# A change to a kernel

A Trainium2 kernel in Tile for eight cores. Each change is traced through the code before it is run; then its result is given, and at the end why.

## The reference

~~~python
import numpy as np
import jax
import jax.numpy as jnp
def _softmax(x, axis=-1):
    return jax.nn.softmax(x, axis=axis)
def _gelu(x):
    return jax.nn.gelu(x, approximate=True)
def _silu(x):
    return jax.nn.silu(x)
def _sigmoid(x):
    return jax.nn.sigmoid(x)
def _layernorm(x, axis=-1, eps=1e-5):
    m = jnp.mean(x, axis=axis, keepdims=True)
    v = jnp.var(x, axis=axis, keepdims=True)
    return (x - m) / jnp.sqrt(v + eps)
def _scatter_add(tgt, idx, src, axis=0):
    return tgt.at[idx].add(src)
def _segment_sum(src, seg, n):
    return jax.ops.segment_sum(src, seg, n)
kernel_name = 'mk_adj_resnorm_d2_adj_128_ea44a4'
def setup_float32(seed: int = 0):
    np.random.seed(seed)
    _w = jnp.asarray
    def _rec_inputs():
        import jax
        import jax.numpy as jnp
        _gk = jax.random.key(0)
        x = -0.000929 + 1 * jax.random.normal(jax.random.fold_in(_gk, 1), (8192, 128), jnp.float32)
        _w = (1.0 + jnp.arange(8192, dtype=jnp.float32)) ** -0.5
        _w = _w / _w.mean()
        _pij = jnp.clip(0.000976562 * _w[:, None] * _w[None, :], 0.0, 1.0)
        _a = jax.random.uniform(jax.random.fold_in(_gk, 2), (8192, 8192)) < _pij
        _a = jnp.logical_or(_a, jnp.swapaxes(_a, -1, -2))
        _a = jnp.logical_or(_a, jnp.eye(8192, dtype=bool))
        _af = _a.astype(jnp.float32)
        _af = _af * jax.random.uniform(jax.random.fold_in(_gk, 3), (8192, 8192), jnp.float32, 0.05, 5.41998)
        adj = _af
        return x, adj
    x, adj = _rec_inputs()
    def _L0_gnn_setup():
        import jax, jax.numpy as jnp
        import numpy as np
        IN_F, OUT_F = (128, 128)
        R, LEV, N = (2, 2, 8192)
        JD = (R - 1) * LEV + 1
        key = jax.random.key(0)
        ks = jax.random.split(key, 7)
        x = jax.random.normal(ks[0], (N, IN_F), dtype=jnp.float32)
        d_list = jax.random.uniform(ks[1], (JD, N), dtype=jnp.float32)
        U = jax.random.normal(ks[2], (N, N), dtype=jnp.float32)
        Vt = jax.random.normal(ks[3], (N, N), dtype=jnp.float32)
        bound = float(np.sqrt(6.0 / (IN_F + OUT_F)))
        weight = jax.random.uniform(ks[4], (IN_F, OUT_F), dtype=jnp.float32, minval=-bound, maxval=bound)
        filt = jax.random.uniform(ks[5], (JD, N), dtype=jnp.float32, minval=0.9, maxval=1.1)
        bias = jnp.zeros((OUT_F,), dtype=jnp.float32)
        return {'x': x, 'd_list': d_list, 'U': U, 'Vt': Vt, 'weight': weight, 'filt': filt, 'bias': bias}
    _L0_gnn_all = _L0_gnn_setup()
    _L0_gnn_in = {k: v for k, v in _L0_gnn_all.items() if k in ('d_list', 'weight', 'filt', 'bias', )}
    del _L0_gnn_all
    def _L1_gnn_setup():
        import jax, jax.numpy as jnp
        import numpy as np
        N, E, D = (8192, 8192, 128)
        key = jax.random.key(0)
        k1, k2 = jax.random.split(key)
        X = jax.random.normal(k1, (N, D), dtype=jnp.float32)
        H = jax.random.uniform(k2, (N, E), dtype=jnp.float32)
        return {'X': X, 'H': H}
    _L1_gnn_all = _L1_gnn_setup()
    _L1_gnn_in = {k: v for k, v in _L1_gnn_all.items() if k in ()}
    del _L1_gnn_all
    return {
        "x": x,
        "adj": adj,
        "L0_gnn_d_list": _L0_gnn_in["d_list"],
        "L0_gnn_weight": _L0_gnn_in["weight"],
        "L0_gnn_filt": _L0_gnn_in["filt"],
        "L0_gnn_bias": _L0_gnn_in["bias"],
    }
def reference_float32(x, adj, L0_gnn_d_list, L0_gnn_weight, L0_gnn_filt, L0_gnn_bias):
    import jax
    import jax.numpy as jnp
    def _L0_gnn_ref(x, d_list, U, Vt, weight, filt, bias):
        import jax, jax.numpy as jnp
        import numpy as np
        IN_F, OUT_F = (128, 128)
        R, LEV, N = (2, 2, 8192)
        JD = (R - 1) * LEV + 1
        xw = x @ weight
        Vxw = Vt @ xw
        scale = jnp.sum(d_list * filt * d_list, axis=0)
        out = U @ (scale[:, None] * Vxw)
        return out + bias
    def _L1_gnn_ref(X, H):
        import jax, jax.numpy as jnp
        import numpy as np
        N, E, D = (8192, 8192, 128)
        msg = jnp.matmul(H.T, X)
        inv_deg = 1.0 / H.sum(axis=0)
        inv_deg = jnp.where(jnp.isinf(inv_deg), 0.0, inv_deg)
        return msg * inv_deg[:, None]
    x = _layernorm(x + _L0_gnn_ref(x, L0_gnn_d_list, adj, adj, L0_gnn_weight, L0_gnn_filt, L0_gnn_bias), axis=-1)
    x = _layernorm(x + _L1_gnn_ref(x, adj), axis=-1)
    return x
_drawn_inputs = setup_float32
def setup_float32(seed=0):
    import zlib
    import numpy as np
    out = dict(_drawn_inputs(seed))
    spreads = {'L0_gnn_bias': (0.0, 0.1)}
    factors = {}
    for name, (base, spread) in spreads.items():
        noise = np.random.default_rng([zlib.crc32(name.encode()), seed]).standard_normal(out[name].shape)
        drawn = base * np.exp(spread * noise) if base else spread * noise
        out[name] = jnp.asarray(drawn.astype(out[name].dtype))
    for name, factor in factors.items():
        out[name] = (out[name] * factor).astype(out[name].dtype)
    return out
def setup_inputs():
    return {k: jnp.asarray(v).astype(jnp.bfloat16) for k, v in setup_float32(0).items()}
def reference(**inputs):
    out = reference_float32(**{k: v.astype(jnp.float32) for k, v in inputs.items()})
    return jax.tree.map(lambda v: v.astype(jnp.bfloat16), out)
~~~

## The kernel

This version passes the check below.

~~~python
import contextlib
import concourse.bass as bass
import concourse.tile as tile
from concourse import mybir
from concourse.replica_groups import get_cc_xor_peer_info
BF = mybir.dt.bfloat16
F32 = mybir.dt.float32
ALU = mybir.AluOpType
ACTF = mybir.ActivationFunctionType
GROUPS = [list(range(8))]
P = 128
KB = 1024
EPS = 1e-5
PEO = {mybir.EngineType.PE}
def input_shard_spec():
    ax = ("core_a", "core_b", "hbm")
    return {
        "x": (ax, None),
        "L0_gnn_d_list": (None, ax),
        "L0_gnn_filt": (None, ax),
    }
def kernel(tc, ins, outs):
    nc = tc.nc
    x, adj = ins["x"], ins["adj"]
    dl, fl = ins["L0_gnn_d_list"], ins["L0_gnn_filt"]
    w, bias = ins["L0_gnn_weight"], ins["L0_gnn_bias"]
    out = outs[0]
    sync_dep = mybir.DependencyInfo(mybir.DependencyClass.Sync, mybir.DependencyReason.DATA)
    with (
        tc.sbuf_pool(name="big", bufs=1) as big,
        tc.sbuf_pool(name="small", bufs=1) as sm,
        tc.psum_pool(name="ps", bufs=1) as pp,
    ):
        at = [big.tile([P, 32, P, 2], BF, name=f"at{k}", offset=16 * KB * k) for k in range(8)]
        xt = [big.tile([P, 8, 256], BF, name=f"xt{c}", offset=128 * KB + 4 * KB * c) for c in range(4)]
        NST = 5
        STG = 144 * KB
        z = [big.tile([P, 8, P], BF, name=f"z{k}", offset=164 * KB + 2 * KB * k) for k in range(8)]
        h = [big.tile([P, 8, 4, 130], BF, name=f"h{g}", offset=180 * KB + g * 8320) for g in range(2)]
        zl = [sm.tile([P, P], BF, name=f"zl{k}", tag="zl", bufs=2) for k in range(8)]
        hl = [sm.tile([P, 4, 130], BF, name=f"hl{g}") for g in range(2)]
        yt = [sm.tile([P, P], BF, name=f"yt{k}") for k in range(2)]
        wt = sm.tile([P, P], BF, name="wt")
        ones = sm.tile([1, P], BF, name="ones")
        zeros = sm.tile([1, P], BF, name="zeros")
        sT = sm.tile([P, 8], F32, name="sT")
        one3 = sm.tile([3, 1], F32, name="one3")
        xb = sm.tile([P, 8, P], F32, name="xb")
        epst = sm.tile([P, 1], F32, name="epst")
        warm = sm.tile([P, 1], F32, name="warm")
        LATE = 112 * KB
        dd = big.tile([3, 1024], BF, name="dd", offset=LATE)
        ff = big.tile([3, 1024], BF, name="ff", offset=LATE + 2 * KB)
        s3 = big.tile([3, 1024], F32, name="s3", offset=LATE + 3 * KB + 1024)
        bt = big.tile([1, P], BF, name="bt", offset=LATE + 8 * KB)
        bsb = big.tile([P, P], F32, name="bsb", offset=LATE + 8 * KB + 512)
        xo = big.tile([P, 4, 256], BF, name="xo", offset=LATE + 9 * KB)
        nc.scalar.dma_start(out=xo[:], in_=x[:, :].rearrange("(c p e) f -> p c (e f)", c=4, e=2))
        st0 = big.tile([P, 2048], BF, name="st0", offset=STG)
        for arm in tc.SwitchCoreId([mybir.EngineType.SP], n=128):
            r0 = 1024 * (arm.logical % 8)
            for d in (0, 2):
                nc.sync.dma_start(out=st0[32 * d : 32 * d + 64], in_=adj[r0 : r0 + 64, 2048 * d : 2048 * d + 4096].rearrange("(q e) (d j) -> e d q j", e=2, d=2)[0])
        nc.scalar.dma_start(out=dd[:], in_=dl[:, :])
        nc.scalar.dma_start(out=ff[:], in_=fl[:, :])
        nc.scalar.dma_start(out=wt[:], in_=w[:, :])
        nc.scalar.dma_start(out=bt[:], in_=bias[:].unsqueeze(0))
        pid = nc.sync.partition_id()
        apid = nc.scalar.partition_id()
        arow = adj[bass.ds(pid * 1024, 1024), :].rearrange("(c s q e) (d j) -> c e s d q j", c=4, s=4, q=32, e=2, d=4)
        acol = adj[:, bass.ds(pid * 1024, 1024)].rearrange("(r c p e) j -> c e p r j", r=8, c=4, p=P, e=2)
        ov = out[:, :].rearrange("(r c p e) f -> c p r (e f)", r=8, c=4, p=P, e=2)
        rows = []
        def throttle(d, q, n):
            if len(q) >= n:
                tc.add_manual_dep(d.ins, q[-n].ins.name, sync_dep, reason="throttle")
            q.append(d)
        def load_chunk(k):
            for c in range(4):
                if (k, c) == (0, 0):
                    nc.vector.tensor_tensor(s3[:], dd[:], ff[:], ALU.mult)
                    nc.vector.tensor_tensor(s3[:], s3[:], dd[:], ALU.mult)
                n = 4 * k + c
                st = big.tile([P, 2048], BF, name=f"st{n}", offset=STG + 4 * KB * (n % NST)) if n else st0
                for d in (0, 2) if n else ():
                    throttle(nc.sync.dma_start(out=st[32 * d : 32 * d + 64], in_=arow[k // 2, k % 2, c, d : d + 2]), rows, 4)
                nc.vector.transpose(
                    at[k][:].rearrange("p m i e -> p m (i e)").bitcast(F32)[:, :, 32 * c : 32 * c + 32],
                    st[:].bitcast(F32).rearrange("p (a m q) -> p m a q", a=2, q=16),
                )
        first = contextlib.ExitStack()
        cc = first.enter_context(tc.collective(replica_groups=GROUPS, shared_outs=[t[:] for t in xt + z], sems=12))
        with tc.manual_schedule(engines={mybir.EngineType.Pool}):
            nc.gpsimd.memset(epst[:], EPS)
            nc.gpsimd.memset(one3[:], 1.0)
            nc.gpsimd.memset(ones[:], 1.0)
            nc.gpsimd.memset(zeros[:], 0.0)
            for g in range(2):
                nc.gpsimd.memset(hl[g][:, :, 128:130], 1.0)
        wsb = big.tile([P, P], BF, name="wsb", offset=LATE + 14 * KB)
        nc.vector.memset(wsb[:], 0.0)
        order = contextlib.ExitStack()
        order.enter_context(tc.manual_schedule(engines=PEO | {mybir.EngineType.DVE}))
        load_chunk(0)
        def to_all(cc, pieces, sem, acquire):
            for arm in tc.SwitchCoreId([mybir.EngineType.Pool]):
                near, far = [], []
                for d in range(8):
                    to = get_cc_xor_peer_info(arm.logical, d, node_id_4=arm.node_id_4)
                    if to.peer_dma_mask == 0xFFFF:
                        near.append(to)
                    else:
                        far.append(to)
                        mask = to.peer_dma_mask
                def send(peers, engines):
                    moves = []
                    for src, dst in pieces:
                        ends = [bass.Dst(dst(arm.logical % 8), rid=to.peer_routing_id, pnc=to.peer_pid, write_sem=sem.sem) for to in peers]
                        moves.append(([src], ends))
                    return bass.RemoteDMATransfer(pieces=moves, dma_engine_mask=engines)
                cc.remote_dma_fused([send(far, mask), send(near, 0xFFFF ^ mask)])
                cc.wait_inc(sem, 64, acquire=[acquire])
        def spread(dst, src):
            return [(src[16 * a : 16 * a + 16], lambda r, a=a: dst[16 * r : 16 * r + 16, a]) for a in range(8)]
        for c in range(3):
            cc.remote_dma_broadcast_einops(xt[c][:], xo[:, c], remote_sem=cc.sems[8 + c], repeat="R (a q) f -> S (R q) a f", sizes={"q": 16})
            cc.wait_inc(cc.sems[8 + c], 16, acquire=[xt[c][:]])
        to_all(cc, spread(xt[3], xo[:, 3]), cc.sems[11], xt[3][:])
        ps2 = [pp.tile([P, 4, P], F32, name=f"ps2_{g}") for g in range(2)]
        py2 = pp.tile([P, 2, 512], F32, name="py2", tag="py", bufs=1)
        invs = [sm.tile([P, 2], F32, name=f"inv{g}") for g in range(4)]
        for t in invs:
            nc.gpsimd.memset(t[:], 0.0)
        ps3 = []
        def new_ps3(g):
            t = pp.tile([P, 2, 129], F32, name=f"ps3_{g}", tag=("py" if g == 3 else f"ps3_{g}"), bufs=1)
            nc.tensor.matmul(t[:].rearrange("p a b -> p (a b)"), zeros[:], zeros[:, 0:1].to_broadcast([1, 258]), start=True, stop=False, skip_group_check=True)
            ps3.append(t)
        def stage1(k, i, w=64):
            py = py2[:, k % 2, 0:P]
            for n in range(64):
                nc.tensor.matmul(
                    py[:, i : i + w],
                    xt[n // 16][:, n % 16 // 2, 128 * (n % 2) : 128 * (n % 2) + 128],
                    at[k][:, n // 2, i : i + w, n % 2],
                    start=(n == 0),
                    stop=(n == 63),
                )
            if i + w == P:
                nc.scalar.copy(yt[k % 2][:], py)
        last_zl = [None]
        def zmat(k, cc):
            pz = pp.tile([P, P], F32, name=f"pz{k}", tag="pz", bufs=1)
            nc.tensor.matmul(pz[:], yt[k % 2][:], wt[:], start=True, stop=True)
            last_zl[0] = nc.scalar.activation(zl[k][:], pz[:], ACTF.Copy, scale=sT[:, k : k + 1])
            to_all(cc, spread(z[k], zl[k]), cc.sems[k], z[k][:])
        def unit2(i, kz):
            for a in range(8):
                nc.tensor.matmul(
                    ps2[i // 4][:, i % 4, :],
                    at[i][:, 8 * (kz // 2) + a, :, kz % 2],
                    z[kz][:, a, :],
                    start=False,
                    stop=(kz == 7 and a == 7),
                    skip_group_check=True,
                )
        nc.scalar.activation(warm[:], epst[:], ACTF.Abs_reciprocal_sqrt)
        for k in range(1, 7):
            load_chunk(k)
        def warm_up(n):
            for i in range(n):
                nc.tensor.matmul(py2[:, 1], wsb[:], wsb[:, 0:1].to_broadcast([P, 512]), start=True, stop=True)
        warm_up(19)
        for g in range(3):
            new_ps3(g)
        for g in range(2):
            nc.tensor.matmul(ps2[g][:].rearrange("p a b -> p (a b)"), zeros[:], zeros[:, 0:1].to_broadcast([1, 512]), start=True, stop=False, skip_group_check=True)
        psT = pp.tile([P, 8], F32, name="psT", tag="pz", bufs=1)
        for k in range(8):
            o = 256 * (k // 2) + k % 2
            nc.tensor.matmul(psT[:, k : k + 1], s3[:, o : o + 255 : 2], one3[:], start=True, stop=True)
        nc.scalar.copy(sT[:], psT[:])
        warm_up(6)
        todo = []
        def units(n):
            todo.sort(key=lambda t: (t[0] // 4, t[1], t[0]))
            for u in todo[:n]:
                unit2(*u)
            del todo[:n]
        plan = [(0, 0, 0), (0, 1, 1), (0, 1, 3), (0, 1, 4), (1, 1, 3), (1, 1, 3), (1, 1, 3), (2, 1, 0)]
        for k in range(8):
            if k == 4:
                load_chunk(7)
            stage1(k, 0)
            units(plan[k][0])
            stage1(k, 64)
            todo += [(k, j) for j in range(k - 1)]
            if k == 1:
                todo += [(0, 0)]
            units(plan[k][1])
            zmat(k, cc)
            if k:
                todo += [(i, k - 1) for i in range(k + 1) if (i, k) != (0, 1)]
            units(plan[k][2])
            if k == 2:
                pb = pp.tile([P, P], F32, name="pb", tag="pz", bufs=1)
                nc.tensor.matmul(pb[:], ones[:], bt[:], start=True, stop=True)
                nc.scalar.copy(bsb[:], pb[:])
                nc.gpsimd.tensor_tensor(xb[:], xo[:].rearrange("p c (e f) -> p (c e) f", e=2), bsb[:].unsqueeze(1).to_broadcast([P, 8, P]), ALU.add)
        n0 = sum(1 for u in todo if u[0] < 4) + 8
        todo = todo[:n0] + [(i, 7) for i in range(4)] + todo[n0:] + [(i, 7) for i in range(4, 8)]
        for u in todo:
            unit2(*u)
        first.close()
        soff = [144 * KB, 128 * KB] + [16 * KB * k for k in range(6)]
        slab = {}
        def load_slab(k, r0, nr, c0, nc_, off):
            t = big.tile([P, nr, nc_], BF, name=f"slab{k}_{r0}_{c0}", offset=off)
            d = nc.sync.dma_start(out=t[:], in_=acol[k // 2, k % 2][:, r0 : r0 + nr, c0 : c0 + nc_])
            throttle(d, rows, 4)
            for r in range(nr):
                for blk in range(c0 // 128, (c0 + nc_) // 128):
                    cl = 256 * (blk // 2) - c0 + blk % 2
                    slab[k, r0 + r, blk] = t[:, r, cl : cl + 255 : 2]
        for k in range(6):
            step = 1 if k < 2 else 2
            for r in range(0, 8, step):
                r = (r + 4) % 8 if k == 0 else r
                load_slab(k, r, step, 0, 1024, soff[k] + 2 * KB * r)
        for g in range(4):
            for k in (6, 7):
                for r, n in {(6, 3): ((0, 4), (4, 4)), (7, 3): ((0, 4), (4, 3), (7, 1))}.get((k, g), ((0, 8),)):
                    load_slab(k, r, n, 256 * g, 256, soff[k] + 4 * KB * g + 512 * r)
        t1 = [big.tile([P, 4, P], F32, name=f"t1_{g}", offset=160 * KB + 2 * KB * g) for g in range(2)]
        h32 = [big.tile([P, 4, P], F32, name=f"h32_{g}", offset=LATE + 2 * KB * g) for g in range(2)]
        def ln(t, n, dst, nm):
            st6 = sm.tile([P, n, 6], F32, name=f"st6{nm}")
            mv = sm.tile([P, n, 2], F32, name=f"mv{nm}")
            rs = sm.tile([P, n], F32, name=f"rs{nm}")
            for q in range(n):
                nc.vector.bn_stats(st6[:, q, :], t[:, q, :])
            for q in range(n):
                nc.vector.bn_aggr(mv[:, q, :], st6[:, q, :])
            nc.scalar.activation(rs[:], mv[:, :, 1], ACTF.Abs_reciprocal_sqrt, bias=epst[:, 0:1])
            for q in range(n):
                nc.vector.tensor_scalar(dst(q), t[:, q, :], mv[:, q, 0:1], rs[:, q : q + 1], ALU.subtract, ALU.mult)
            return mv, rs
        with tc.collective(replica_groups=GROUPS, shared_outs=[t[:] for t in h], sems=2) as cc:
            norm = []
            for g in range(2):
                nc.vector.tensor_tensor(t1[g][:], ps2[g][:], xb[:, 4 * g : 4 * g + 4, :], ALU.add)
                mv, rs = ln(t1[g], 4, lambda q: hl[g][:, q, 0:128], f"a{g}")
                cc.remote_dma_broadcast_einops(h[g][:].rearrange("p r k f -> p r (k f)"), hl[g][:].rearrange("p k f -> p (k f)"), remote_sem=cc.sems[g], repeat="R p f -> S p R f")
                cc.wait_inc(cc.sems[g], 16, acquire=[h[g][:]])
                norm.append((mv, rs))
            for g, (mv, rs) in enumerate(norm):
                for q in range(4):
                    nc.gpsimd.tensor_scalar(h32[g][:, q, :], t1[g][:, q, :], mv[:, q, 0:1], rs[:, q : q + 1], ALU.subtract, ALU.mult)
        y = [big.tile([P, 2, P], F32, name=f"y{g}", offset=LATE + 8 * KB + KB * g) for g in range(4)]
        ob = [big.tile([P, 2, P], BF, name=f"ob{g}", offset=LATE + 12 * KB + 512 * g) for g in range(4)]
        og = [big.tile([P, 8, 256], BF, name=f"og{g}", offset=96 * KB + 4 * KB * g) for g in range(4)]
        with tc.collective(replica_groups=GROUPS, shared_outs=[t[:] for t in og], sems=4) as cc:
            new_ps3(3)
            def kt3(k, r, blks):
                for blk in blks:
                    nc.tensor.matmul(
                        ps3[blk // 2][:, blk % 2, :],
                        slab[k, r, blk],
                        h[k // 4][:, r, k % 4, 0:129],
                        start=False,
                        stop=(k == 7 and r == 7),
                        skip_group_check=True,
                    )
            kr = [(k, r) for k in range(8) for r in range(8)]
            whole = 44
            for k, r in kr[:whole]:
                kt3(k, r, range(8))
            rest = [(g, k, r) for g in range(4) for k, r in kr[whole:]]
            early = [u for u in rest if u[0] == 3 and u[1] < 6]
            rest = [u for u in rest if u not in early]
            at2 = rest.index((2, 7, 0))
            for g, k, r in rest[:at2] + early + rest[at2:]:
                kt3(k, r, (2 * g, 2 * g + 1))
            order.enter_context(tc.manual_schedule(engines={mybir.EngineType.Activation}))
            st6 = [[sm.tile([P, 6], F32, name=f"st6y{g}{q}") for q in range(2)] for g in range(4)]
            mv = [[sm.tile([P, 2], F32, name=f"mvy{g}{q}") for q in range(2)] for g in range(4)]
            rs = [[sm.tile([P, 1], F32, name=f"rsy{g}{q}") for q in range(2)] for g in range(4)]
            fin = [sm.tile([P, 2], mybir.dt.int32, name=f"fin{g}") for g in range(4)]
            rec = [sm.tile([P, 2], F32, name=f"rec{g}") for g in range(4)]
            def degrees(g):
                nc.vector.reciprocal(rec[g][:], ps3[g][:, :, 128])
                nc.vector.tensor_scalar(fin[g][:], rec[g][:], 0.0, 0.0, ALU.mult, ALU.is_equal)
                nc.vector.copy_predicated(invs[g][:], fin[g][:], rec[g][:])
            for g in range(4):
                degrees(g)
                yy = [y[g][:, q, :] for q in range(2)]
                oo = [ob[g][:, q, :] for q in range(2)]
                for q in range(2):
                    nc.vector.scalar_tensor_tensor(
                        yy[q], ps3[g][:, q, 0:128], invs[g][:, q : q + 1], h32[g // 2][:, 2 * (g % 2) + q, :], ALU.mult, ALU.add
                    )
                for q in range(2):
                    nc.vector.bn_stats(st6[g][q][:], yy[q])
                for q in range(2):
                    nc.vector.bn_aggr(mv[g][q][:], st6[g][q][:])
                    nc.scalar.activation(rs[g][q][:], mv[g][q][:, 1:2], ACTF.Abs_reciprocal_sqrt, bias=epst[:, 0:1])
                for q in range(2):
                    nc.vector.tensor_scalar(oo[q], yy[q], mv[g][q][:, 0:1], rs[g][q][:], ALU.subtract, ALU.mult)
                nc.scalar.dma_start(out=ov[g][:, 0], in_=ob[g][:].rearrange("p a f -> p (a f)"), cond=apid == 0)
            for arm in tc.SwitchCoreId([mybir.EngineType.Pool]):
                rank = arm.logical % 8
                to = get_cc_xor_peer_info(arm.logical, rank, node_id_4=arm.node_id_4)
                if rank:
                    for g, q, n in ((0, 0, 2), (1, 0, 2), (2, 0, 2), (3, 0, 1), (3, 1, 1)):
                        cc.remote_dma(
                            og[g][:, rank, 128 * q : 128 * q + 128 * n],
                            ob[g][:, q : q + n].rearrange("p a f -> p (a f)"),
                            remote_sem=cc.sems[g],
                            pid=to.peer_pid,
                            routing_id=to.peer_routing_id,
                            dma_engine_mask=to.peer_dma_mask,
                        )
                else:
                    cc.wait_entry_barrier(synchronizes=[t[:] for t in og])
                    n = sum(get_cc_xor_peer_info(arm.logical + r, r, node_id_4=arm.node_id_4).peer_dma_mask.bit_count() for r in range(1, 8))
                    for g in range(4):
                        cc.wait_inc(cc.sems[g], n if g < 3 else 2 * n, acquire=[og[g][:]])
            for g in range(4):
                nc.sync.dma_start(out=ov[g][:, 1:8], in_=og[g][:, 1:8], cond=pid == 0)
        order.close()
~~~

## The check

Each version is built for the chip and then run in the instruction-level simulator with its race detector on. The run must end, and the outputs must be finite and agree with the reference within bounds. A version can fail by a data race, a semaphore race, a deadlock, NaN or inf, wrong values, a read of memory that it has not written, or a refusal by the build. The simulator fills memory that was never written with NaN and refuses most reads of bytes that still belong to an earlier tile. Tile gives a tile its slot at its first write; tiles of one tag take their slots in the order in which the code first writes them, while other ready work may be reordered; a deadlock over slots is found when the kernel is built.

## Change 1, to the kernel above

~~~diff
--- before.py
+++ after.py
@@ -122,10 +122,11 @@
                 cc.wait_inc(sem, 64, acquire=[acquire])
         def spread(dst, src):
             return [(src[16 * a : 16 * a + 16], lambda r, a=a: dst[16 * r : 16 * r + 16, a]) for a in range(8)]
-        for c in range(3):
+        for c in range(2):
             cc.remote_dma_broadcast_einops(xt[c][:], xo[:, c], remote_sem=cc.sems[8 + c], repeat="R (a q) f -> S (R q) a f", sizes={"q": 16})
             cc.wait_inc(cc.sems[8 + c], 16, acquire=[xt[c][:]])
-        to_all(cc, spread(xt[3], xo[:, 3]), cc.sems[11], xt[3][:])
+        for c in (2, 3):
+            to_all(cc, spread(xt[c], xo[:, c]), cc.sems[8 + c], xt[c][:])
         ps2 = [pp.tile([P, 4, P], F32, name=f"ps2_{g}") for g in range(2)]
         py2 = pp.tile([P, 2, 512], F32, name="py2", tag="py", bufs=1)
         invs = [sm.tile([P, 2], F32, name=f"inv{g}") for g in range(4)]
@@ -136,17 +137,18 @@
             t = pp.tile([P, 2, 129], F32, name=f"ps3_{g}", tag=("py" if g == 3 else f"ps3_{g}"), bufs=1)
             nc.tensor.matmul(t[:].rearrange("p a b -> p (a b)"), zeros[:], zeros[:, 0:1].to_broadcast([1, 258]), start=True, stop=False, skip_group_check=True)
             ps3.append(t)
-        def stage1(k, i, w=64):
+        def stage1(k, i, w=64, n0=0, n1=64):
             py = py2[:, k % 2, 0:P]
-            for n in range(64):
+            for n in range(n0, n1):
                 nc.tensor.matmul(
                     py[:, i : i + w],
                     xt[n // 16][:, n % 16 // 2, 128 * (n % 2) : 128 * (n % 2) + 128],
                     at[k][:, n // 2, i : i + w, n % 2],
-                    start=(n == 0),
+                    start=(n == 0 and k > 0),
                     stop=(n == 63),
+                    skip_group_check=True,
                 )
-            if i + w == P:
+            if i + w == P and n1 == 64:
                 nc.scalar.copy(yt[k % 2][:], py)
         last_zl = [None]
         def zmat(k, cc):
@@ -180,7 +182,7 @@
             o = 256 * (k // 2) + k % 2
             nc.tensor.matmul(psT[:, k : k + 1], s3[:, o : o + 255 : 2], one3[:], start=True, stop=True)
         nc.scalar.copy(sT[:], psT[:])
-        warm_up(6)
+        warm_up(14)
         todo = []
         def units(n):
             todo.sort(key=lambda t: (t[0] // 4, t[1], t[0]))
@@ -191,9 +193,15 @@
         for k in range(8):
             if k == 4:
                 load_chunk(7)
-            stage1(k, 0)
-            units(plan[k][0])
-            stage1(k, 64)
+            if k == 0:
+                nc.tensor.matmul(py2[:, 0, 0:P], zeros[:], zeros[:, 0:1].to_broadcast([1, P]), start=True, stop=False, skip_group_check=True)
+                for n in ((0, 32), (32, 48), (48, 64)):
+                    stage1(k, 0, 64, *n)
+                    stage1(k, 64, 64, *n)
+            else:
+                stage1(k, 0)
+                units(plan[k][0])
+                stage1(k, 64)
             todo += [(k, j) for j in range(k - 1)]
             if k == 1:
                 todo += [(0, 0)]
~~~

### Trace

1. The hunks in order.
 - Hunk 1: the broadcast loop shrinks from c = 0, 1, 2 to c = 0, 1. Slab c = 2 joins c = 3 in `to_all(cc, spread(xt[c], xo[:, c]), cc.sems[8 + c], xt[c][:])`. This touches xt[2], xo[:, 2], semaphore 10 and the Pool queue.
 - Hunk 2: `stage1` gains `n0`, `n1`, `start=(n == 0 and k > 0)`, `skip_group_check=True`, and a copy guarded by `n1 == 64`. This touches py2, xt, at and yt.
 - Hunk 3: `warm_up(6)` becomes `warm_up(14)`, on py2 bank 1 and wsb.
 - Hunk 4: for k = 0, a zero matmul opens py2[:, 0, 0:128], then n runs in three ranges alternating over two column halves. Other k keep the old order. `units(plan[0][0])` is dropped for k = 0.

2. Layout of xt[2]. The broadcast put `R (a q) f` at `S (R q) a f` with q = 16: source partition 16a+q of rank R lands at partition 16R+q, index a. `spread` gives pieces `src[16 * a : 16 * a + 16]` to `dst[16 * r : 16 * r + 16, a]`, r being `arm.logical % 8` of the sender. For rank 3, a = 5: source partitions 80..95 go to partitions 48..63, index 5, which is the place the einops gives. Eight ranks times eight a fill 128 partitions by 8 by 256, so xt[2] is written completely. Is the late-bound `c` a danger? The lambda binds `a=a` and takes `dst` as a parameter of `spread`, called anew for each c, so no variable of the outer loop leaks.

3. Semaphore 10. The broadcast waited for 16; `to_all` waits with `cc.wait_inc(sem, 64, acquire=[acquire])`. Which count is due? The increments come from two fused transfers per sender, one with the far mask and one with `0xFFFF ^ mask`. The transfer's shape (8 pieces of 16 partitions, 512-byte rows, eight peers, same masks) is that of c = 3, whose constant is 64 in the passing code, and the count rests on peers and masks, not on c. Does anything else increment 10? z uses `cc.sems[k]` with 0..7, the broadcasts now use 8 and 9, and c = 3 uses 11. Twelve are declared. In this collective each semaphore is incremented by one stream alone, so no wait here can be met by another stream's increments. This also respects the Trainium skill's DMA page, which warns that two DMAs in flight sharing one semaphore can satisfy a wait early.

4. Could consecutive sends stop all cores? If the c = 2 wait holds Pool before the c = 3 send, every core has already issued c = 2 by then: its send precedes its wait in the same arm. The data come from xo, loaded by a scalar-queue DMA that depends on no peer. Every rank therefore reaches c = 2, the 64 arrives, and c = 3 follows.

5. Lifetime of xo. It lies at 112+9 KiB, inside at[7], which `load_chunk(7)` writes at k = 4. The c = 2 read now comes from `remote_dma_fused` instead of the broadcast. The source is passed as the AP `src[...]` of tile xo in `pieces`, so it is a tracked access, and at[7]'s first write must wait for xo's accessors to be released. PE never waits on xo before k = 4 in a way that reverses this: the xt waits need only the sends. No cycle follows.

6. Ring load. Two fused sends now follow each other. Per send there are 8 pieces × 16 rows × 8 peers = 1024 rows; two give 2048. The Trainium skill's SBUF page places the descriptor scratch at 16 KiB per partition, and its DMA page gives 16-byte descriptors with rings of 16 partitions per side. That is 16 × 16384 / 16 = 16384 per side under that reading, so the doubled burst is well below it.

7. The accumulation at k = 0. py2 is [128, 2, 512] fp32, two banks of 2 KiB; `k % 2` = 0 selects bank 0. The zero matmul has `start=True`: it clears the bank's bits over all four quadrants, writes zeros to columns 0..127 and sets their bits. Operands: zeros [1, 128] stationary, zeros[:, 0:1] broadcast to [1, 128] moving, output 128×128. Both are bf16 on partition 0, K = 1, which is legal, and `zeros` is set by a Pool memset that precedes it as a tracked write.
 - First trips: (0,32) with columns 0..63, then 64..127. At n = 0, start is `0 == 0 and 0 > 0` = False, so both halves add onto zero.
 - Middle: (32,48) adds to 0..63, then to 64..127. No start occurs, so no half's bits are cleared.
 - Last: (48,64), n = 63 carries stop. Each half has 32+16+16 = 64 products.
 The question is whether interleaving two open groups in one bank loses a partial sum. The PSUM page says a second `first_mm` would clear the other's bits; here only the zero matmul has it. The suspicion fails on `n == 0 and k > 0`.

8. The copy at k = 0. `i + w == P and n1 == 64` is true only for the sixth call, stage1(0, 64, 64, 48, 64). At that point columns 0..63 were finished by the fifth. yt[0] is written once, before zmat(0). For k > 0 the default n1 = 64 gives one copy after the second half, as before.

9. k > 0. Half 0 starts at n = 0 and finishes all 64; half 64's start clears bits of bank k % 2, while half 0's data remain and receive no further adds. At k = 2 bank 0 is started afresh, after the yt[0] copy by dependency on py2. `skip_group_check=True` only relaxes a check and changes no flag.

10. xt indices. n 0..31 reads xt[0] and xt[1], 32..47 xt[2], 48..63 xt[3]: the three ranges match the arrival order, and each read follows the acquire for its slab.

11. Bank neighbours on PE. The zero matmul (K = 1) stands directly before K = 128 matmuls to the same bank. Could different row tiles collide? The TensorE page has matmuls starting and completing in program order, while the PSUM page warns of writes from different row tiles of one tiling mode. A full-height matmul begins at row 0, the same start row as the zero matmul, so it is not a disjoint tile beside it. ACT reads bank 0 only after the sixth call, by Tile's bank tracking.

12. warm_up(14). All 14 write py2[:, 1], bank 1, each with start and stop; k = 1 restarts that bank. wsb at 126 KiB is still intact, since at[7] comes at k = 4. PE is manually ordered, so these stand after the psT matmuls and before k = 0.

13. Dropped `units(0)` and names. plan[0][0] is 0 with an empty todo, so nothing is lost. The loop name `n` at kernel level holds tuples, but no closure reads it, and the later `n0 = sum(...)` is separate from the parameter `n0`. PSUM tags and SBUF sizes are unchanged.

14. Weighing. The riskiest new access is the interleaved accumulation into py2 bank 0; it is closed by the single start in the zero matmul and `start=(n == 0 and k > 0)`. The next is semaphore 10's new count, closed by the identical transfer shape of c = 3. What remains is the builder's unseen treatment of two fused sends in a row. The forecast is a pass.

Verdict before the run: it passes the check (chance of passing: 88 in 100).

### Result

The version passed the check.

## Why change 1 passed

A near version gave wrong values:

~~~text
AssertionError: relative error 2.794608e-01 > 2e-2
assert 0.2794607902322479 < 0.02
~~~

From that version to this one:

~~~diff
--- before.py
+++ after.py
@@ -145,5 +145,5 @@
                     xt[n // 16][:, n % 16 // 2, 128 * (n % 2) : 128 * (n % 2) + 128],
                     at[k][:, n // 2, i : i + w, n % 2],
-                    start=(n == 0),
+                    start=(n == 0 and k > 0),
                     stop=(n == 63),
                     skip_group_check=True,
@@ -195,4 +195,5 @@
                 load_chunk(7)
             if k == 0:
+                nc.tensor.matmul(py2[:, 0, 0:P], zeros[:], zeros[:, 0:1].to_broadcast([1, P]), start=True, stop=False, skip_group_check=True)
                 for n in ((0, 32), (32, 48), (48, 64)):
                     stage1(k, 0, 64, *n)
~~~

The weak place is the k = 0 accumulation in py2 bank 0. Its two column halves are open at once, because `for n in ((0, 32), (32, 48), (48, 64))` calls `stage1(k, 0, 64, *n)` and then `stage1(k, 64, 64, *n)`. The Trainium skill's PSUM page gives the deciding rule: a starting matmul clears the written-bits of the whole 2 KiB bank in the quadrants it writes, and a later matmul without start overwrites where the bit is clear.

Here the only start in that bank at k = 0 is the zero matmul over `py2[:, 0, 0:P]`, which sets the bits of all 128 columns. After it `start=(n == 0 and k > 0)` is False for both halves, so all 64 products of each half are added.

The near version has `start=(n == 0)` and no zero matmul. Columns 0..63 gather n = 0..31, then the start for columns 64..127 clears their bits. At n = 32 the first half overwrites its 32 products and ends with n = 32..63 only. That wrong half passes through `yt[0]` into z[0] and on, which fits the finite relative error of 0.279. The message names no tile; the two differing lines do.

For k > 0 the second half's start comes after the first half's n = 63, so nothing more is added there.

The trace in hindsight. Step 7 decided it. Step 4 has a false premise: "If the c = 2 wait holds Pool before the c = 3 send". By default `wait_inc` executes nothing and holds no engine; this core's later accesses to `xt[2]` wait, and the c = 3 send makes none, so its conclusion stands more simply. Step 3 rested on the passing code's 64 for c = 3; the pass supports that count for c = 2. Step 6 guessed at a ring reading and row count, step 11 at row tiles, and step 5 at tracking of xo's accessors; the pass shows no simulator fault there and leaves the chip open. The doubt in step 14 about two fused sends in a row is settled for the build and simulator. The other counts, 64 products per half and 64 pieces filling xt[2], recount correctly.

To carry over. When a change interleaves two column groups of one PSUM bank, find every matmul with start there and check that none falls while the other group still has products to add; one zero matmul over both groups with no later start keeps both sums.
